# A change to a kernel

A Trainium2 kernel in raw Bass. Each change is traced through the code before it is run; then its result is given, and at the end why.

## The inputs

From the reference program:

~~~python
kernel_name = 'mk_perceiver_d1_seqx_r8_60ffd0'
~~~

The reference program's inputs, by name, type and shape:

~~~text
x: float32 [1, 128, 512]
ctx_4096: float32 [1, 2048, 512]
L0_xattn_Wq: float32 [1536, 512]
L0_xattn_Wk: float32 [384, 512]
L0_xattn_Wv: float32 [384, 512]
L0_xattn_Wo: float32 [512, 1536]
L0_attn_W_in: float32 [2048, 512]
L0_attn_conv_w: float32 [1024, 4]
L0_attn_conv_b: float32 [1024]
L0_attn_Wx: float32 [64, 1024]
L0_attn_dt_ln_w: float32 [32]
L0_attn_b_ln_w: float32 [16]
L0_attn_c_ln_w: float32 [16]
L0_attn_Wdt: float32 [1024, 32]
L0_attn_dt_bias: float32 [1024]
L0_attn_A: float32 [1024, 16]
L0_attn_D_param: float32 [1024]
L0_attn_W_out: float32 [512, 1024]
L0_ffn_gate_w: int32 [512, 1792]
L0_ffn_gate_z: int32 [4, 1792]
L0_ffn_gate_s: float32 [4, 1792]
L0_ffn_up_w: int32 [512, 1792]
L0_ffn_up_z: int32 [4, 1792]
L0_ffn_up_s: float32 [4, 1792]
L0_ffn_down_w: int32 [1792, 512]
L0_ffn_down_z: int32 [14, 512]
L0_ffn_down_s: float32 [14, 512]
~~~

## The kernel

This version passes the check below. Parts that the changes do not touch are left out, as marked.

~~~python
from contextlib import ExitStack
import concourse.bass as bass
from concourse import mybir
F32 = mybir.dt.float32
F32R = mybir.dt.float32r
I32 = mybir.dt.int32
ALU = mybir.AluOpType
ACT = mybir.ActivationFunctionType
AX_X = mybir.AxisListType.X
P = 128
T = 128
D = 512
KD = D // P
CTX = 2048
S = CTX + T
KV, G, HD = 4, 4, 96
HK = HD + 1
VW = HD + 2
CH = 256
NCH = 1 + CTX // CH
KT = S // P
NT = KV * KT
LAG = 4
NP = LAG + 1
DI = 1024
DT = DI // P
N = 16
CP = 12
R = 32
TAPS = 4
I = 1792
IT = I // P
GI = 4
ZC = 448
LATE = 8
FIRST = 8
CONV = ((0, 1), (2, 3), (4, 5), (6,), (7,))
SOFT = ((0, 2), (2, 4), (4, 8))
DT_B_C = ((0, R), (R, R + N), (R + N, R + 2 * N))
SCALE = float(HD) ** -0.5
LN_EPS = 1e-5
RMS_EPS = 1e-6
def chunk_cols(j):
    return (CTX, CTX + T) if j == 0 else ((j - 1) * CH, j * CH)
def build(nc, A, out):
    with ExitStack() as ctx:
        count = [0]
        def sem(name):
            return ctx.enter_context(nc.semaphore(name))
        def pair(name):
            return ctx.enter_context(nc.psum_tensor(name, [P, 1024], F32))
        def at(offset, name, shape, dt=F32):
            with ExitStack() as hold:
                if offset:
                    count[0] += 1
                    hold.enter_context(nc.sbuf_tensor(f"skip{count[0]}", [P, offset // 4], F32))
                return hold.enter_context(nc.sbuf_tensor(name, shape, dt))
        class Row:
            def __init__(self, start):
                self.at = start
# ... lines 61 to 70 left out
        ident = fixed.put("ident", [P, P])
        conv_w = fixed.put("conv_w", [P, DT, TAPS])
        conv_b = fixed.put("conv_b", [P, DT])
        a_par = fixed.put("a_par", [P, DT, N])
        d_par = fixed.put("d_par", [P, DT])
# ... lines 76 to 81 left out
        one = fixed.put("one", [P, 1])
        r_sum = fixed.put("r_sum", [P, G])
# ... lines 84 to 88 left out
        KH = keys.put("KH", [HK, KV, S], F32R)
        kl_at = keys.at
        KL = keys.put("KL", [HK, KV, S], F32R)
        vh_at = keys.at
        VH = keys.put("VH", [P, KV, KT, VW], F32R)
        vl_at = keys.at
        VL = keys.put("VL", [P, KV, KT, VW], F32R)
        q_at = keys.at
        QH = keys.put("QH", [HK, KV, G * T], F32R)
        QL = keys.put("QL", [HK, KV, G * T], F32R)
        r_at = keys.at
        proj = Row(r_at)
        WKH, WKL, WVH, WVL = [proj.put(n, [P, KD, KV * HD], F32R) for n in ("WKH", "WKL", "WVH", "WVL")]
        HH = [proj.put(f"HH{i}", [P, KD, CH], F32R) for i in range(2)]
        HL = [proj.put(f"HL{i}", [P, KD, CH], F32R) for i in range(2)]
        c_raw = [proj.put(f"c_raw{i}", [P, KD, CH]) for i in range(2)]
# ... lines 105 to 107 left out
        PH = [att.put(f"PH{i}", [P, G * T], F32R) for i in range(NP)]
        PL = [att.put(f"PL{i}", [P, G * T], F32R) for i in range(NP)]
        WO = [att.put(f"WO{i}", [HD, G, D]) for i in range(2)]
# ... lines 111 to 114 left out
        o_raw = att.put("o_raw", [HK, G * T])
        ZB = D * 4
        homes = [at(r_at, "rows_a", [P, 2, D], I32), at(zs, "rows_b", [P, 2, D], I32),
                 at(q_at, "rows_c", [P, 2, KV * G * T], I32), at(q_at + ZB, "rows_d", [P, 2, KV * G * T], I32)]
        homes += [at(vl_at + 2 * ZB * i, f"rows_late{i}", [P, 2, D], I32) for i in range(LATE - 2)]
        w_gate = at(k_at, "w_gate", [P, KD - 1, I])
        w_up = at(kl_at, "w_up", [P, KD - 1, I])
        last_row = (KD - 1) * I * 4
# ... lines 123 to 142 left out
        d_diag = at(kl_at + tail + D * 4, "d_diag", [P, DT, P])
# ... lines 144 to 158 left out
        banks = [pairs[i // 2][:, i % 2 * 512:(i % 2 + 1) * 512] for i in range(8)]
        aux = [[banks[4], banks[5]], [banks[6], banks[7]]]
        scores = [banks[0], banks[1], banks[3]]
        names = (
            "x_in wk_in wv_in wo_in0 wo_in1 wout_in winu_in wing_in wing_late wx_in par_in ctx_in0 ctx_in1 wq_in0 wq_in1 "
            "zs_in0 zs_in1 zs_in2 zs_in3 zs_in4 zs_in5 zs_in6 zs_in7 zs_in8 zs_in9 wgate_in wup_in wdn_in out_done "
            "consts pads stat_ok rstd_ok xn_ok wk_split wv_split ctx_split wraw_free wq_free raw_free "
            "kv_filled kv_high kv_free aux_filled0 aux_filled1 aux_free0 aux_free1 q_high xT_copy wk_high "
            "q_ok max_ok negmax_ok s_filled exp_ok pl_ok pv_ok head_done o_raw_ok x_acc ident_ok tail_ok conv_half "
            "deq_int deq_cast deq_sub deq_pool deq_dve nT_filled nT_act nT_dve u_filled g_filled conv_a conv_ok sil_a u_ok gsil_a gs_ok "
            "ssm_filled rms_ok spn_ok tr_filled dt_ok dt_one diag_ok delta_filled dl_a delta_ok du_ok "
            "bb_filled bb_act bb_dve zero_ok dA_ok dBu_dve dBu_pool scan_ok yc_ok yc_pool y_filled x_new y2_ok y2_used x2_ok "
# ... lines 171 to 174 left out
        aux_free = [q["aux_free0"], q["aux_free1"]]
        aux_items = []
        step_extra = {}
        def add_aux(item):
            aux_items.append(item)
# ... lines 180 to 205 left out
        for step in range(NT + LAG):
            for it in step_extra[step]:
                add_aux(it)
        add_aux(("sm", KV - 1))
        for half in range(2):
            add_aux(("pr", KV - 1, half))
        aux_index = {it: i for i, it in enumerate(aux_items)}
        def aux_of(item):
            i = aux_index[item]
            return i % 2, i // 2
        def projected(h):
            pair, k = aux_of(("pr", h, 1))
            return aux_filled[pair], k + 1
        def w_row(kind, g):
            if g == KD - 1:
                return (w_gate3 if kind == "gate" else w_up3)[:, :]
            return (w_gate if kind == "gate" else w_up)[:, g, :]
        def piece(kind, g, c):
            if kind == "down":
                return w_dn[:, g, :] if g < IT - 1 else w_dnx[:, 0, :]
            return w_row(kind, g)[:, c * ZC:(c + 1) * ZC]
        units = [(k, KD - 1, c) for k in ("gate", "up") for c in range(I // ZC)] + [u for h in range(KV) for u in units_of(h)]
        owner = [-1] * FIRST + [h for h in range(KV) for _ in units_of(h)]
        by_pool = len(units) - LATE
        slots = []
        for h, turn in ((-1, (0, 1)), (0, (0, 1, 2)), (1, (0, 1, 2, 3)), (2, (1, 2, 3))):
            slots += [turn[i % len(turn)] for i in range(owner[:by_pool].count(h))]
        slots += [1, 2] + list(range(4, LATE + 2))
        def rows_landed(u):
            return q[f"zs_in{slots[u]}"], 32 * slots[:u + 1].count(slots[u])
        def before_in_slot(u):
            return max((v for v in range(u) if slots[v] == slots[u]), default=None)
        def weights_landed(u):
            kind, g, _ = units[u]
            if kind == "down":
                return q["wdn_in"], 16 * (owner[u] + 1 if g < IT - 1 else KV + 1)
            return q["wgate_in" if kind == "gate" else "wup_in"], 16 * (1 + (g + 1) % KD)
        def zeros_at(u):
            return homes[slots[u]][:, 0, :]
        def scales_at(u):
            return homes[slots[u]][:, 1, :].bitcast(F32)
        def scaled_by_dve(u):
            return u >= by_pool and units[u][0] == "down"
        def scaled(u):
            n = sum(scaled_by_dve(i) for i in range(u + 1))
            return (q["deq_dve"], n) if scaled_by_dve(u) else (q["deq_pool"], u + 1 - n)
        def low_part(s):
            return q["pl_ok"], s + 1
        def u_bank(i):
            return banks[(0, 0, 1, 1, 6, 6, 7, 5)[i]]
        def bcast(k):
            return ((B_b if k < 4 else C_b)[:, 4 * (k % 4):4 * (k % 4) + 4, :],
                    banks[(0, 1, 4, 5)[k % 4]][:, :].rearrange("p (i t) -> p i t", i=4))
        def z_of(k):
            bank, col = ((5, 0), (6, 2 * T), (7, 0))[k]
            return banks[bank][:, col:col + (SOFT[k][1] - SOFT[k][0]) * T].rearrange("p (i t) -> p i t", t=T)
        def parts_before(i):
            return i + (i > 0)
        def decay(i, part):
            if i == 0:
                return dA0[:, part * N // 2:(part + 1) * N // 2, :]
            return pairs[2 * part][:, :].rearrange("p (n t) -> p n t", n=N // 2)
        block = ctx.enter_context(nc.Block())
        @block.sync
        def _(sp_q):
            def load(dst, src, s):
                sp_q.dma_start(dst, src).then_inc(q[s], 16)
# ... lines 273 to 278 left out
            for j in range(1, NCH):
                if nq < KV:
                    if nq < 2:
                        sp_q.wait_ge(q["wraw_free"], nq + 1)
                        sp_q.wait_ge(q["kv_filled"], 2 + nq)
                    else:
                        sp_q.wait_ge(q["wq_free"], nq - 1)
                    load(w_raw[nq % 2][:], A["wq"][:, :, nq * G * HD:(nq + 1) * G * HD], f"wq_in{nq % 2}")
                    nq += 1
                if j + 2 < NCH:
                    sp_q.wait_ge(q["raw_free"], j)
                    load(c_raw[(j + 1) % 2][:], A["ctx"][:, :, (j + 1) * CH:(j + 2) * CH], f"ctx_in{(j + 1) % 2}")
            load(conv_w[:], A["conv_w"], "par_in")
            load(conv_b[:], A["conv_b"], "par_in")
# ... lines 293 to 299 left out
            def load_unit():
                nonlocal unit
                former = before_in_slot(unit)
                if former is not None:
                    sp_q.wait_ge(*scaled(former))
                kind, g, c = units[unit]
                n = D if kind == "down" else ZC
                for dst, src in ((zeros_at(unit), A[kind + "_z"]), (scales_at(unit), A[kind + "_s"])):
                    load(dst[:, 0:n], src[g:g + 1, c * n:(c + 1) * n].to_broadcast([P, n]), f"zs_in{slots[unit]}")
                unit += 1
# ... lines 310 to 317 left out
            for h in range(KV):
# ... lines 319 to 336 left out
                if h + 2 < KV:
                    sp_q.wait_ge(*projected(h))
                    load(WO[h % 2][:], A["wo"][:, (h + 2) * G:(h + 3) * G, :], f"wo_in{h % 2}")
            sp_q.wait_ge(*projected(KV - 1))
            load(w_out[2][:], A["w_out"][:, 6:DT, :], "wout_in")
            load_unit()
            load_unit()
            sp_q.wait_ge(q["y_filled"], DT)
            sp_q.wait_ge(q["y2_ok"], DT)
            while unit < len(units):
                load_unit()
            sp_q.wait_ge(q["fin_ok"], 1)
            sp_q.dma_start(out, y_out[:]).then_inc(q["out_done"], 16)
            sp_q.wait_ge(q["out_done"], 16)
        @block.gpsimd
        def _(pool):
# ... lines 353 to 356 left out
            pool.memset(one[:], 1.0)
            pool.wait_ge(q["zero_ok"], 1)
            pool.affine_select(out=ident[:], in_=ident[:], compare_op=ALU.not_equal, fill=1.0, base=0,
                               pattern=[[-1, P]], channel_multiplier=1).then_inc(q["consts"], 1)
            pads = [(a[HD:HK, h, :], v) for a, v in ((KH, 1.0), (KL, 0.0)) for h in range(KV)]
            pads += [(QL[HD:HK, :, :], 0.0), (VH[:, :, :, HD:VW], 1.0), (VL[:, :, :, HD:VW], 0.0)]
            for j in range(1, NCH):
                b = (j - 1) % 2
                pool.wait_ge(q[f"ctx_in{b}"], 16 * ((j - 1) // 2 + 1))
                if j >= 2:
                    pool.wait_ge(q["kv_filled"], kv_items_upto(j - 2))
                    pool.tensor_scalar(HH[j % 2][:], c_raw[b][:], 1.0, None, ALU.mult).then_inc(q["ctx_split"], 1)
                pool.wait_ge(q["ctx_split"], 2 * j - 1)
                pool.tensor_tensor(HL[j % 2][:], c_raw[b][:], HH[j % 2][:].bitcast(F32),
                                   ALU.subtract).then_inc(q["ctx_split"], 1)
                pool.wait_ge(q["ctx_split"], 2 * j)
                pool.sem_inc(q["raw_free"], 1)
                if j >= 3:
                    for m in range(j - 3, j - 2 if j < NCH - 1 else len(pads)):
# ... lines 376 to 378 left out
            def dequantise(u):
                kind, g, c = units[u]
                pool.wait_ge(*weights_landed(u))
                pool.wait_ge(*rows_landed(u))
                w = piece(kind, g, c)
                n = D if kind == "down" else ZC
                pool.tensor_tensor(w.bitcast(I32), w.bitcast(I32), zeros_at(u)[:, 0:n],
                                   ALU.subtract).then_inc(q["deq_int"], 1)
                pool.wait_ge(q["deq_int"], u + 1)
                pool.tensor_copy(w, w.bitcast(I32)).then_inc(q["deq_cast"], 1)
                pool.wait_ge(q["deq_cast"], u + 1)
                pool.tensor_tensor(w, w, scales_at(u)[:, 0:n], ALU.mult).then_inc(q["deq_pool"], 1)
            for u in range(by_pool):
                dequantise(u)
            def outer(i):
                pool.wait_ge(q["du_ok"], 1 if i < 2 else 2 if i < 4 else 3)
                pool.tensor_tensor(dBu[i % 3][:], B_b[:], du[:, i:i + 1, :].to_broadcast([P, N, T]),
                                   ALU.mult).then_inc(q["dBu_pool"], 1)
            def share_of_c(i, lo, hi, scans):
                n = slice(lo, hi)
                pool.wait_ge(q["scan_ok"], 2 * i + scans)
                pool.tensor_tensor(dBu[i % 3][:, n, :], dBu[i % 3][:, n, :], C_b[:, n, :],
                                   ALU.mult).then_inc(q["yc_pool"], 1)
            pool.wait_ge(q["bb_dve"], 3)
            pool.wait_ge(q["bb_act"], 1)
# ... lines 404 to 412 left out
        def _(act):
            def rstd(src, dst, e, scale=1.0):
                act.activation(dst, src, ACT.Ln, bias=e, scale=scale).then_inc(q["act_seq"], 1)
                seq[0] += 1
                act.wait_ge(q["act_seq"], seq[0])
                return act.activation(dst, dst, ACT.Exp, scale=-0.5)
            seq = [0]
            def chain(ins):
                ins.then_inc(q["act_seq"], 1)
                seq[0] += 1
                act.wait_ge(q["act_seq"], seq[0])
            def take_nT(k):
                act.wait_ge(q["nT_filled"], 2 * k)
                act.activation(x_T[:, 0:KD // 2, :], banks[4][:, 0:2 * T].rearrange("p (k t) -> p k t", k=2),
                               ACT.Copy).then_inc(q["nT_act"], 1)
# ... lines 428 to 431 left out
            def evac_aux(item):
                pair, k = aux_of(item)
                act.wait_ge(aux_filled[pair], k + 1)
                src = aux[pair][0]
                if item[0] == "xT":
                    v = src[:, :].rearrange("p (k t) -> p k t", k=KD)
                    act.activation(x_nT[:], v, ACT.Copy).then_inc(q["xT_copy"], 1)
                    act.wait_ge(q["xT_copy"], 1)
                    act.sem_inc(aux_free[pair], 1)
                elif item[0] == "q":
                    for dst, v in query_moves(QH, src, item[1]):
                        last = act.activation(dst, v, ACT.Copy)
                    last.then_inc(q["q_high"], 1)
                elif item[0] == "nm":
                    act.activation(QH[HD:HK, item[1], :], src[HD:HK, :], ACT.Copy).then_inc(aux_free[pair], 1)
            evac_aux(("xT",))
            act.wait_ge(q["wk_in"], 16)
            for half in range(2):
                k = slice(KD // 2 * half, KD // 2 * (half + 1))
                act.activation(WKH[:, k, :], w_raw[0][:, k, :], ACT.Copy).then_inc(q["wk_high"], 1)
            act.wait_ge(q["ctx_in0"], 16)
            act.activation(HH[1][:], c_raw[0][:], ACT.Copy).then_inc(q["ctx_split"], 1)
            n = 0
            for j in range(NCH):
                lo, hi = chunk_cols(j)
                for part in range(kv_parts(j)):
                    act.wait_ge(q["kv_filled"], n + 1)
                    src = banks[n % 4]
                    if part < 2:
# ... lines 461 to 463 left out
                    else:
                        v = src[:, 0:KV * HD].rearrange("p (h d) -> p h d", h=KV)
                        act.activation(VH[:, :, lo // P + part - 2, 0:HD], v, ACT.Copy).then_inc(q["kv_high"], 1)
                    n += 1
                for item in pre[j]:
                    if item[0] in ("q", "nm"):
                        evac_aux(item)
            for s in range(NT + LAG):
                h, t = s // KT, s % KT
                if s < NT:
                    act.wait_ge(q["s_filled"], s + 1)
                    if s == 0:
                        act.wait_ge(q["kv_filled"], kv_items_upto(NCH - 1))
                    if s >= NP:
                        act.wait_ge(q["pv_ok"], s - LAG)
                    act.activation(PH[s % NP][:], scores[s % 3][:, :], ACT.Exp, scale=SCALE)
                    act.activation(scores[s % 3][:, :], scores[s % 3][:, :], ACT.Exp, scale=SCALE).then_inc(q["exp_ok"], 1)
                if s >= LAG and (s - LAG) % KT == KT - 1:
                    hd = (s - LAG) // KT
                    act.wait_ge(q["head_done"], hd + 1)
                    if hd >= 1:
                        act.wait_ge(*projected(hd - 1))
                    act.activation(o_raw[:], banks[2][0:HK, :], ACT.Copy).then_inc(q["o_raw_ok"], 1)
                    if hd == KV - 2:
                        act.dma_start(w_inu[:], A["w_in"][:, :, 0:DI]).then_inc(q["winu_in"], 16)
                    elif hd == KV - 1:
                        for dst, src, done in ((w_x[:], A["w_x"], "wx_in"),
# ... lines 491 to 497 left out
                for item in step_extra[s]:
                    if item[0] == "nm":
                        evac_aux(item)
            act.wait_ge(q["par_in"], 16 * 7)
            act.activation(conv_w[:], conv_w[:], ACT.Copy, scale=0.5)
            act.activation(conv_b[:], conv_b[:], ACT.Copy, scale=0.5).then_inc(q["conv_half"], 1)
            for i in range(DT):
                last = act.activation(d_diag[:, i, :], ident[:], ACT.Copy, scale=d_par[:, i:i + 1])
            last.then_inc(q["diag_ok"], 1)
            act.wait_ge(q["stat_ok"], 2)
            rstd(stats[:, 7:8], norm[:, 0:1], eps[:, 0:1]).then_inc(q["rstd_ok"], 1)
            take_nT(1)
            def sigmoid(dst, src):
                chain(act.activation(dst, src, ACT.Exp, scale=-1.0))
                chain(act.activation(dst, dst, ACT.Ln, bias=1.0))
                return act.activation(dst, dst, ACT.Exp, scale=-1.0)
# ... lines 514 to 527 left out
            def gate_sigmoid(half):
                act.wait_ge(q["g_filled"], half + 1)
                sigmoid(g_s[:, 4 * half:4 * half + 4, :],
                        banks[2 + half][:, :].rearrange("p (i t) -> p i t", i=4)).then_inc(q["gsil_a"], 1)
# ... lines 532 to 546 left out
            def take_bcast(k):
                act.wait_ge(q["bb_filled"], k + 1)
                dst, src = bcast(k)
                act.activation(dst, src, ACT.Copy).then_inc(q["bb_act"], 1)
# ... lines 551 to 594 left out
        def _(dve):
            seq = [0]
            def chain(ins):
                ins.then_inc(q["dve_seq"], 1)
                seq[0] += 1
                dve.wait_ge(q["dve_seq"], seq[0])
            def norm_rows(k):
                x = x_res[:, :] if k < 2 else banks[2][:, :]
                chain(dve.bn_stats(stats[:, 0:6], x))
                dve.bn_aggr(stats[:, 6:8], stats[:, 0:6]).then_inc(q["stat_ok"], 1)
                dve.wait_ge(q["stat_ok"], k + 1)
                dve.wait_ge(q["rstd_ok"], k + 1)
                for half in range(2):
                    c = slice(half * D // 2, (half + 1) * D // 2)
                    dve.tensor_scalar(x_n[:, c], x[:, c], stats[:, 6:7], norm[:, 0:1],
                                      ALU.subtract, ALU.mult).then_inc(q["xn_ok"], 1)
            def take_nT(k):
                dve.wait_ge(q["nT_filled"], 2 * k)
                dve.tensor_copy(x_T[:, KD // 2:, :], banks[5][:, 0:2 * T].rearrange("p (k t) -> p k t",
                                                                                    k=2)).then_inc(q["nT_dve"], 1)
# ... lines 615 to 617 left out
            dve.tensor_copy(ident_r[:], ident[:]).then_inc(q["ident_ok"], 1)
            def wk_low(half):
                k = slice(KD // 2 * half, KD // 2 * (half + 1))
                dve.wait_ge(q["wk_high"], half + 1)
                dve.tensor_tensor(WKL[:, k, :], w_raw[0][:, k, :], WKH[:, k, :].bitcast(F32),
                                  ALU.subtract).then_inc(q["wk_split"], 1)
            wk_low(0)
            wk_low(1)
            dve.wait_ge(q["wk_split"], 2)
            dve.sem_inc(q["wraw_free"], 1)
            dve.wait_ge(q["wv_in"], 16)
            chain(dve.tensor_copy(WVH[:], w_raw[1][:]))
# ... lines 630 to 632 left out
            def take_aux(item):
                pair, k = aux_of(item)
                a, b = aux[pair]
                if item[0] != "pr" or item[1] < KV - 1:
                    dve.wait_ge(aux_filled[pair], k + 1)
                if item[0] == "sm":
                    dve.reciprocal(r_sum[:], a[:, 0:G]).then_inc(aux_free[pair], 1)
                    dve.wait_ge(aux_free[pair], k + 1)
                elif item[0] == "pr":
                    for m, bk in enumerate((a, b)):
                        if item[1] == KV - 1 and m == 0:
                            dve.wait_ge(q["tail_ok"], item[2] + 1)
                        elif item[1] == KV - 1:
                            dve.wait_ge(aux_filled[pair], k + 1)
                        dve.scalar_tensor_tensor(x_res[:], bk[:, :], r_sum[:, 2 * item[2] + m:2 * item[2] + m + 1],
                                                 x_res[:], ALU.mult, ALU.add).then_inc(q["x_acc"], 1)
                        dve.wait_ge(q["x_acc"], G * item[1] + 2 * item[2] + m + 1)
                    dve.sem_inc(aux_free[pair], 1)
                elif item[0] == "q":
                    h = item[1]
                    dve.wait_ge(q["q_high"], h + 1)
                    for (dst, v), (high, _) in zip(query_moves(QL, a, h), query_moves(QH, a, h)):
                        last = dve.tensor_tensor(dst, v, high.bitcast(F32), ALU.subtract)
                    last.then_inc(aux_free[pair], 1)
                elif item[0] == "mx":
                    _, h, j = item
                    lo, hi = chunk_cols(j)
                    w = hi - lo
                    for m, bk in enumerate((a, b)):
                        last = dve.tensor_reduce(part_max[:, 2 * m:2 * m + 2, j],
                                                 bk[:, 0:2 * w].rearrange("p (g t) -> p g t", g=2), AX_X, ALU.max)
                    last.then_inc(aux_free[pair], 1)
                    if j == NCH - 1:
                        dve.wait_ge(aux_free[pair], k + 1)
                        dve.tensor_reduce(neg_max[:, HD + G * h:HD + G * (h + 1)], part_max[:], AX_X, ALU.max,
                                          negate=True).then_inc(q["max_ok"], 1)
                        dve.wait_ge(q["max_ok"], h + 1)
# ... lines 670 to 675 left out
            def take_bcast(k):
                dve.wait_ge(q["bb_filled"], k + 1)
                dst, src = bcast(k)
                dve.tensor_copy(dst, src).then_inc(q["bb_dve"], 1)
            def zero_unit():
                nonlocal unit
                kind, g, c = units[unit]
                dve.wait_ge(*weights_landed(unit))
                dve.wait_ge(*rows_landed(unit))
                w = piece(kind, g, c)
                n = D if kind == "down" else ZC
                dve.tensor_tensor(w, w.bitcast(I32), zeros_at(unit)[:, 0:n], ALU.subtract).then_inc(q["deq_sub"], 1)
                if scaled_by_dve(unit):
                    dve.wait_ge(q["deq_sub"], unit + 1 - by_pool)
                    dve.tensor_tensor(w, w, scales_at(unit)[:, 0:n], ALU.mult).then_inc(q["deq_dve"], 1)
                unit += 1
# ... lines 692 to 712 left out
            for s in range(NT + LAG):
# ... lines 714 to 717 left out
                if s < NT:
                    dve.wait_ge(q["exp_ok"], s + 1)
                    if s >= NP:
                        dve.wait_ge(q["pv_ok"], s - LAG)
                    dve.tensor_tensor(PL[s % NP][:], scores[s % 3][:, :], PH[s % NP][:].bitcast(F32),
                                      ALU.subtract).then_inc(q["pl_ok"], 1)
            take_aux(("sm", KV - 1))
            take_aux(("pr", KV - 1, 0))
            take_aux(("pr", KV - 1, 1))
            norm_rows(1)
            take_nT(1)
            dve.memset(dt_t[R:R + 1, :], 1.0).then_inc(q["dt_one"], 1)
            dve.memset(dA0[:, :, 0:1], 0.0).then_inc(q["zero_ok"], 1)
            for p in range(len(CONV) + 1):
                if p < len(CONV):
# ... lines 733 to 764 left out
            def grow(i, half):
                n = slice(half * N // 2, (half + 1) * N // 2)
                dve.tensor_tensor(dBu[i][:, n, :], B_b[:, n, :], du[:, i:i + 1, :].to_broadcast([P, N // 2, T]),
                                  ALU.mult).then_inc(q["dBu_dve"], 1)
# ... lines 769 to 787 left out
            def times_c(i, lo, hi, scans):
                n = slice(lo, hi)
                dve.wait_ge(q["scan_ok"], 2 * i + scans)
                dve.tensor_tensor(dBu[i % 3][:, n, :], dBu[i % 3][:, n, :], C_b[:, n, :], ALU.mult).then_inc(q["yc_ok"], 1)
# ... lines 792 to 829 left out
            for m in range(ffn_groups()):
                n = min(GI, IT - GI * m) * T
                dve.wait_ge(q["fs_a"], m + 1)
                hs = h_T[:, GI * m:GI * m + n // T, :].rearrange("p i t -> p (i t)")
                chain(dve.scalar_tensor_tensor(f_sig[m % 2][:, 0:n], f_sig[m % 2][:, 0:n], 1.0, banks[2 * (m % 2)][:, 0:n],
                                               ALU.add, ALU.mult))
                for _ in range(2 if m < ffn_groups() - 1 else 0):
                    zero_unit()
                dve.wait_ge(q["up_filled"], m + 1)
                dve.scalar_tensor_tensor(hs, f_sig[m % 2][:, 0:n], 0.5, banks[2 * (m % 2) + 1][:, 0:n],
                                         ALU.mult, ALU.mult).then_inc(q["h_part"], 1)
            dve.wait_ge(q["down_filled"], 1)
            dve.wait_ge(q["x_new"], 1)
            dve.tensor_tensor(y_out[:], banks[5][:, :], x_res[:], ALU.add).then_inc(q["fin_ok"], 1)
        @block.tensor
        def _(pe):
            def mm3(dst, wh, wl, xh, xl, start, stop):
                pe.matmul(dst, wh, xh, start=start, stop=False)
                pe.matmul(dst, wh, xl, start=False, stop=False)
                return pe.matmul(dst, wl, xh, start=False, stop=stop)
            def hold_clock(n):
                for _ in range(n):
                    pe.matmul(banks[0][:, 0:P], ident[:], ident[:], start=True, stop=True)
            def start_aux(item):
                pair, k = aux_of(item)
                if k >= 1:
                    pe.wait_ge(aux_free[pair], k)
                a, b = aux[pair]
                if item[0] == "xT":
                    pe.wait_ge(q["consts"], 1)
                    for k4 in range(KD):
                        pe.wait_ge(q["xn_ok"], 1 + k4 // 2)
                        last = pe.transpose(a[:, k4 * T:(k4 + 1) * T], x_n[:, k4 * P:(k4 + 1) * P], ident[:])
                elif item[0] == "q":
                    h = item[1]
                    pe.wait_ge(q["xT_copy"], 1)
                    pe.wait_ge(q[f"wq_in{h % 2}"], 16 * (h // 2 + 1))
                    for m in range(G * HD // P):
                        for k4 in range(KD):
                            last = pe.matmul(a[:, m * T:(m + 1) * T], w_raw[h % 2][:, k4, m * P:(m + 1) * P],
                                             x_nT[:, k4, :], start=(k4 == 0), stop=(k4 == KD - 1))
                elif item[0] == "mx":
                    _, h, j = item
                    lo, hi = chunk_cols(j)
                    if h == 0:
                        pe.wait_ge(q["kv_high"], kv_items_upto(j - 1) + 1)
                    pe.wait_ge(q["q_high"], h + 1)
                    for g in range(G):
                        bk = (a, b)[g // 2]
                        w = hi - lo
                        last = pe.matmul(bk[:, (g % 2) * w:(g % 2 + 1) * w], QH[0:HD, h, g * T:(g + 1) * T],
                                         KH[0:HD, h, lo:hi], start=True, stop=True)
                elif item[0] == "nm":
                    h = item[1]
                    pe.wait_ge(q["max_ok"], h + 1)
                    pe.wait_ge(q["ident_ok"], 1)
                    for g in range(G):
                        c = G * h + g
                        last = pe.matmul(a[0:HK, g * T:(g + 1) * T], neg_max[:, c:c + HK], ident_r[:],
                                         start=True, stop=True)
                elif item[0] == "sm":
                    h = item[1]
                    pe.wait_ge(q["o_raw_ok"], h + 1)
                    for g in range(G):
                        last = pe.transpose(a[:, g:g + 1], o_raw[HD:HK, g * T:(g + 1) * T], one[HD:HK, :])
                elif item[0] == "pr":
                    _, h, half = item
                    if half == 0:
                        pe.wait_ge(q[f"wo_in{h % 2}"], 16 * (h // 2 + 1))
                    for m, bk in enumerate((a, b)):
                        g = 2 * half + m
                        last = pe.matmul(bk[:, :], o_raw[0:HD, g * T:(g + 1) * T], WO[h % 2][:, g, :],
                                         start=True, stop=True)
                        if h == KV - 1 and m == 0:
                            last.then_inc(q["tail_ok"], 1)
                last.then_inc(aux_filled[pair], 1)
                if item[0] == "q" and item[1] + 2 < KV:
                    pe.wait_ge(aux_filled[pair], aux_of(item)[1] + 1)
                    pe.sem_inc(q["wq_free"], 1)
            start_aux(("xT",))
            n = 0
            for j in range(NCH):
                lo, hi = chunk_cols(j)
# ... lines 913 to 915 left out
                    pe.wait_ge(q["xT_copy"], 1)
                    pe.wait_ge(q["wk_in"], 16)
                else:
                    pe.wait_ge(q["ctx_split"], 2 * j)
                for part in range(kv_parts(j)):
                    if n >= 4:
                        pe.wait_ge(q["kv_free"], n - 3)
# ... lines 923 to 955 left out
            for s in range(NT + LAG):
# ... lines 957 to 969 left out
                if 0 <= v < NT:
                    hd, t = v // KT, v % KT
                    pe.wait_ge(*low_part(v))
                    if t == 0 and hd >= 1:
                        pe.wait_ge(q["o_raw_ok"], hd)
                    last = mm3(banks[2][0:HK, :], VH[:, hd, t, 0:HK], VL[:, hd, t, 0:HK],
                               PH[v % NP][:], PL[v % NP][:], t == 0, t == KT - 1)
                    last.then_inc(q["pv_ok"], 1)
                    if t == KT - 1:
                        pe.wait_ge(q["pv_ok"], v + 1)
                        pe.sem_inc(q["head_done"], 1)
            hold_clock(3)
            start_aux(("sm", KV - 1))
            start_aux(("pr", KV - 1, 0))
            start_aux(("pr", KV - 1, 1))
            hold_clock(11)
            def transposes(k):
                for k4 in range(KD):
                    pe.wait_ge(q["xn_ok"], 2 * k + 1 + k4 // 2)
                    last = pe.transpose(banks[4 + k4 // 2][:, k4 % 2 * T:(k4 % 2 + 1) * T],
                                        x_n[:, k4 * P:(k4 + 1) * P], ident[:])
                    if k4 % 2 == 1:
                        last.then_inc(q["nT_filled"], 1)
            def half_ready(k, k4):
                pe.wait_ge(q[("nT_act", "nT_dve")[k4 // 2]], k)
            transposes(1)
            pe.wait_ge(q["winu_in"], 16)
            for i in range(DT):
                for k4 in range(KD):
                    if i == 0:
                        half_ready(1, k4)
                    last = pe.matmul(u_bank(i)[:, (i % 2) * T:(i % 2 + 1) * T], w_inu[:, k4, i * P:(i + 1) * P],
# ... lines 1002 to 1126 left out
def ffn_groups():
    return (IT + GI - 1) // GI
def kv_parts(j):
    return 3 if j == 0 else 2 + CH // P
# ... lines 1131 to 1141 left out
def query_moves(dst, src, h):
# ... lines 1143 to 1158 left out
    return [(dst[d:d + n, h, g * T:(g + 1) * T], src[p:p + n, m * T:(m + 1) * T]) for g, d, m, p, n in whole]
def kv_items_upto(j):
    return sum(kv_parts(i) for i in range(j + 1))
def down_tiles(h):
    lo = (h * KT * VW) // D
    hi = ((h + 1) * KT * VW) // D
    return lo, (IT if h == KV - 1 else hi)
def units_of(h):
    u = [(k, h, c) for k in ("gate", "up") for c in range(I // ZC) if h < KD - 1]
    lo, hi = down_tiles(h)
    return u + [("down", i, 0) for i in range(lo, hi)]
def kernel(**inputs):
    import numpy as np
    import concourse.bacc as bacc
    from concourse.bass_utils import run_bass_kernel_spmd
    def rows(a, parts=P):
        return np.ascontiguousarray(a.reshape(-1, parts, a.shape[-1]).transpose(1, 0, 2))
    v = {k: np.asarray(a) for k, a in inputs.items()}
    m = {k[8:] if k.startswith("L0_attn_") else k: a for k, a in v.items()}
    third = HD // (KV - 1)
    k_rows = [r for h in range(KV - 1) for r in (*range(h * HD, (h + 1) * HD),
                                                 *range((KV - 1) * HD + h * third, (KV - 1) * HD + (h + 1) * third))]
    data = {
        "x": v["x"][0],
        "ctx": rows(v["ctx_4096"][0].T),
        "wq": rows(v["L0_xattn_Wq"].T),
        "wk": rows(v["L0_xattn_Wk"][k_rows].T),
        "wv": rows(v["L0_xattn_Wv"].T),
        "wo": rows(v["L0_xattn_Wo"].T, HD),
        "w_in": rows(m["W_in"].T),
        "conv_w": rows(m["conv_w"]),
        "conv_b": m["conv_b"].reshape(DT, P).T,
        "a": rows(m["A"]),
        "d": m["D_param"].reshape(DT, P).T,
        "ln_dt": m["dt_ln_w"].reshape(1, R),
        "ln_b": m["b_ln_w"].reshape(1, N),
        "ln_c": m["c_ln_w"].reshape(1, N),
        "w_x": rows(m["Wx"].T),
        "w_dt": m["Wdt"].T,
        "dt_bias": m["dt_bias"].reshape(1, DI),
        "w_out": rows(m["W_out"].T),
        "gate_w": rows(v["L0_ffn_gate_w"]),
        "up_w": rows(v["L0_ffn_up_w"]),
        "down_w": rows(v["L0_ffn_down_w"]),
        "gate_z": v["L0_ffn_gate_z"], "gate_s": v["L0_ffn_gate_s"],
        "up_z": v["L0_ffn_up_z"], "up_s": v["L0_ffn_up_s"],
        "down_z": v["L0_ffn_down_z"], "down_s": v["L0_ffn_down_s"],
    }
    nc = bacc.Bacc("TRN2", target_bir_lowering=False, num_devices=1)
    arrays, aps = {}, {}
    for name, a in data.items():
        a = np.ascontiguousarray(a)
        arrays["in_" + name] = a
        aps[name] = nc.dram_tensor("in_" + name, a.shape, mybir.dt.from_np(a.dtype), kind="ExternalInput").ap()
    out = nc.dram_tensor("y", (T, D), F32, kind="ExternalOutput").ap()
    build(nc, aps, out)
    r = run_bass_kernel_spmd(nc, [arrays], core_ids=[0])
    return r.results[0]["y"].reshape(1, T, D)
~~~

## The check

Each version is built for the chip and then run in the instruction-level simulator with its race detector on. The run must end, and the outputs must be finite and agree with the reference within bounds. A version can fail by a data race, a semaphore race, a deadlock, NaN or inf, wrong values, a read of memory that it has not written, or a refusal by the build. The simulator fills memory that was never written with NaN and refuses most reads of bytes that still belong to an earlier tile.

## Change 1, to the kernel above

~~~diff
--- before.py
+++ after.py
@@ -32,9 +32,10 @@
 IT = I // P
 GI = 4
 ZC = 448
-LATE = 8
+LATE = 14
 FIRST = 8
-CONV = ((0, 1), (2, 3), (4, 5), (6,), (7,))
+QUIET = -1
+CONV = ((0,), (1,), (2, 3), (4, 5), (6,), (7,))
 SOFT = ((0, 2), (2, 4), (4, 8))
 DT_B_C = ((0, R), (R, R + N), (R + N, R + 2 * N))
 SCALE = float(HD) ** -0.5
@@ -116,7 +117,9 @@
         ZB = D * 4
         homes = [at(r_at, "rows_a", [P, 2, D], I32), at(zs, "rows_b", [P, 2, D], I32),
                  at(q_at, "rows_c", [P, 2, KV * G * T], I32), at(q_at + ZB, "rows_d", [P, 2, KV * G * T], I32)]
-        homes += [at(vl_at + 2 * ZB * i, f"rows_late{i}", [P, 2, D], I32) for i in range(LATE - 2)]
+        scan_at = r_at + 2048 + 2 * N * T * 4
+        homes += [at(scan_at + 2 * ZB * i, f"rows_early{i}", [P, 2, D], I32) for i in range(4)]
+        homes += [at(vl_at + 2 * ZB * i, f"rows_late{i}", [P, 2, D], I32) for i in range(6)]
         w_gate = at(k_at, "w_gate", [P, KD - 1, I])
         w_up = at(kl_at, "w_up", [P, KD - 1, I])
         last_row = (KD - 1) * I * 4
@@ -159,12 +162,14 @@
         banks = [pairs[i // 2][:, i % 2 * 512:(i % 2 + 1) * 512] for i in range(8)]
         aux = [[banks[4], banks[5]], [banks[6], banks[7]]]
         scores = [banks[0], banks[1], banks[3]]
+        rest = scores[NT % 3]
+        HALF = G * T // 2
         names = (
             "x_in wk_in wv_in wo_in0 wo_in1 wout_in winu_in wing_in wing_late wx_in par_in ctx_in0 ctx_in1 wq_in0 wq_in1 "
-            "zs_in0 zs_in1 zs_in2 zs_in3 zs_in4 zs_in5 zs_in6 zs_in7 zs_in8 zs_in9 wgate_in wup_in wdn_in out_done "
+            "zs_in0 zs_in1 zs_in2 zs_in3 zs_in4 zs_in5 zs_in6 zs_in7 zs_in8 zs_in9 zs_in10 zs_in11 zs_in12 zs_in13 wgate_in wup_in wdn_in out_done "
             "consts pads stat_ok rstd_ok xn_ok wk_split wv_split ctx_split wraw_free wq_free raw_free "
             "kv_filled kv_high kv_free aux_filled0 aux_filled1 aux_free0 aux_free1 q_high xT_copy wk_high "
-            "q_ok max_ok negmax_ok s_filled exp_ok pl_ok pv_ok head_done o_raw_ok x_acc ident_ok tail_ok conv_half "
+            "q_ok max_ok negmax_ok s_filled exp_ok pl_ok pv_ok head_done o_raw_ok half_done rest_done o_rest x_acc ident_ok first_high first_low tail_ok conv_half "
             "deq_int deq_cast deq_sub deq_pool deq_dve nT_filled nT_act nT_dve u_filled g_filled conv_a conv_ok sil_a u_ok gsil_a gs_ok "
             "ssm_filled rms_ok spn_ok tr_filled dt_ok dt_one diag_ok delta_filled dl_a delta_ok du_ok "
             "bb_filled bb_act bb_dve zero_ok dA_ok dBu_dve dBu_pool scan_ok yc_ok yc_pool y_filled x_new y2_ok y2_used x2_ok "
@@ -206,8 +211,8 @@
         for step in range(NT + LAG):
             for it in step_extra[step]:
                 add_aux(it)
-        add_aux(("sm", KV - 1))
         for half in range(2):
+            add_aux(("sum", half))
             add_aux(("pr", KV - 1, half))
         aux_index = {it: i for i, it in enumerate(aux_items)}
         def aux_of(item):
@@ -224,13 +229,14 @@
             if kind == "down":
                 return w_dn[:, g, :] if g < IT - 1 else w_dnx[:, 0, :]
             return w_row(kind, g)[:, c * ZC:(c + 1) * ZC]
-        units = [(k, KD - 1, c) for k in ("gate", "up") for c in range(I // ZC)] + [u for h in range(KV) for u in units_of(h)]
-        owner = [-1] * FIRST + [h for h in range(KV) for _ in units_of(h)]
+        rows_of = [(k, g, c) for g in (KD - 1, *range(KD - 1)) for k in ("gate", "up") for c in range(I // ZC)]
+        units = rows_of + [("down", i, 0) for i in range(IT)]
+        owner = [-1] * FIRST + [g for _, g, _ in rows_of[FIRST:]] + [h for h in range(KV) for _ in range(*down_tiles(h))]
         by_pool = len(units) - LATE
         slots = []
         for h, turn in ((-1, (0, 1)), (0, (0, 1, 2)), (1, (0, 1, 2, 3)), (2, (1, 2, 3))):
             slots += [turn[i % len(turn)] for i in range(owner[:by_pool].count(h))]
-        slots += [1, 2] + list(range(4, LATE + 2))
+        slots += [1, 2] + list(range(4, 14)) + [1, 2]
         def rows_landed(u):
             return q[f"zs_in{slots[u]}"], 32 * slots[:u + 1].count(slots[u])
         def before_in_slot(u):
@@ -252,7 +258,7 @@
         def low_part(s):
             return q["pl_ok"], s + 1
         def u_bank(i):
-            return banks[(0, 0, 1, 1, 6, 6, 7, 5)[i]]
+            return banks[(0, 1, 6, 6, 7, 7, 0, 5)[i]]
         def bcast(k):
             return ((B_b if k < 4 else C_b)[:, 4 * (k % 4):4 * (k % 4) + 4, :],
                     banks[(0, 1, 4, 5)[k % 4]][:, :].rearrange("p (i t) -> p i t", i=4))
@@ -286,7 +292,7 @@
                     load(w_raw[nq % 2][:], A["wq"][:, :, nq * G * HD:(nq + 1) * G * HD], f"wq_in{nq % 2}")
                     nq += 1
                 if j + 2 < NCH:
-                    sp_q.wait_ge(q["raw_free"], j)
+                    sp_q.wait_ge(*((q["first_low"], 1) if j == 1 else (q["raw_free"], j - 1)))
                     load(c_raw[(j + 1) % 2][:], A["ctx"][:, :, (j + 1) * CH:(j + 2) * CH], f"ctx_in{(j + 1) % 2}")
             load(conv_w[:], A["conv_w"], "par_in")
             load(conv_b[:], A["conv_b"], "par_in")
@@ -341,6 +347,12 @@
             load(w_out[2][:], A["w_out"][:, 6:DT, :], "wout_in")
             load_unit()
             load_unit()
+            sp_q.wait_ge(q["delta_ok"], len(SOFT))
+            sp_q.wait_ge(q["dA_ok"], 4)
+            sp_q.wait_ge(q["zero_ok"], 2)
+            sp_q.wait_ge(q["scan_ok"], 2)
+            for _ in range(4):
+                load_unit()
             sp_q.wait_ge(q["y_filled"], DT)
             sp_q.wait_ge(q["y2_ok"], DT)
             while unit < len(units):
@@ -360,16 +372,15 @@
                                pattern=[[-1, P]], channel_multiplier=1).then_inc(q["consts"], 1)
             pads = [(a[HD:HK, h, :], v) for a, v in ((KH, 1.0), (KL, 0.0)) for h in range(KV)]
             pads += [(QL[HD:HK, :, :], 0.0), (VH[:, :, :, HD:VW], 1.0), (VL[:, :, :, HD:VW], 0.0)]
-            for j in range(1, NCH):
+            for j in range(2, NCH):
                 b = (j - 1) % 2
                 pool.wait_ge(q[f"ctx_in{b}"], 16 * ((j - 1) // 2 + 1))
-                if j >= 2:
-                    pool.wait_ge(q["kv_filled"], kv_items_upto(j - 2))
-                    pool.tensor_scalar(HH[j % 2][:], c_raw[b][:], 1.0, None, ALU.mult).then_inc(q["ctx_split"], 1)
-                pool.wait_ge(q["ctx_split"], 2 * j - 1)
+                pool.wait_ge(q["kv_filled"], kv_items_upto(j - 2))
+                pool.tensor_scalar(HH[j % 2][:], c_raw[b][:], 1.0, None, ALU.mult).then_inc(q["ctx_split"], 1)
+                pool.wait_ge(q["ctx_split"], 2 * j - 3)
                 pool.tensor_tensor(HL[j % 2][:], c_raw[b][:], HH[j % 2][:].bitcast(F32),
                                    ALU.subtract).then_inc(q["ctx_split"], 1)
-                pool.wait_ge(q["ctx_split"], 2 * j)
+                pool.wait_ge(q["ctx_split"], 2 * j - 2)
                 pool.sem_inc(q["raw_free"], 1)
                 if j >= 3:
                     for m in range(j - 3, j - 2 if j < NCH - 1 else len(pads)):
@@ -389,7 +400,13 @@
                 pool.wait_ge(q["deq_cast"], u + 1)
                 pool.tensor_tensor(w, w, scales_at(u)[:, 0:n], ALU.mult).then_inc(q["deq_pool"], 1)
             for u in range(by_pool):
+                if u == QUIET:
+                    pool.wait_ge(q["xn_ok"], 4)
                 dequantise(u)
+            pool.wait_ge(q["head_done"], KV)
+            for i in range(DT):
+                last = pool.tensor_scalar(d_diag[:, i, :], ident[:], d_par[:, i:i + 1], None, ALU.mult)
+            last.then_inc(q["diag_ok"], 1)
             def outer(i):
                 pool.wait_ge(q["du_ok"], 1 if i < 2 else 2 if i < 4 else 3)
                 pool.tensor_tensor(dBu[i % 3][:], B_b[:], du[:, i:i + 1, :].to_broadcast([P, N, T]),
@@ -450,7 +467,7 @@
                 k = slice(KD // 2 * half, KD // 2 * (half + 1))
                 act.activation(WKH[:, k, :], w_raw[0][:, k, :], ACT.Copy).then_inc(q["wk_high"], 1)
             act.wait_ge(q["ctx_in0"], 16)
-            act.activation(HH[1][:], c_raw[0][:], ACT.Copy).then_inc(q["ctx_split"], 1)
+            act.activation(HH[1][:], c_raw[0][:], ACT.Copy).then_inc(q["first_high"], 1)
             n = 0
             for j in range(NCH):
                 lo, hi = chunk_cols(j)
@@ -468,6 +485,9 @@
                 for item in pre[j]:
                     if item[0] in ("q", "nm"):
                         evac_aux(item)
+            act.wait_ge(q["par_in"], 16 * 7)
+            act.activation(conv_w[:], conv_w[:], ACT.Copy, scale=0.5)
+            act.activation(conv_b[:], conv_b[:], ACT.Copy, scale=0.5).then_inc(q["conv_half"], 1)
             for s in range(NT + LAG):
                 h, t = s // KT, s % KT
                 if s < NT:
@@ -480,10 +500,12 @@
                     act.activation(scores[s % 3][:, :], scores[s % 3][:, :], ACT.Exp, scale=SCALE).then_inc(q["exp_ok"], 1)
                 if s >= LAG and (s - LAG) % KT == KT - 1:
                     hd = (s - LAG) // KT
-                    act.wait_ge(q["head_done"], hd + 1)
+                    act.wait_ge(*((q["head_done"], hd + 1) if hd < KV - 1 else (q["half_done"], 1)))
                     if hd >= 1:
                         act.wait_ge(*projected(hd - 1))
                     act.activation(o_raw[:], banks[2][0:HK, :], ACT.Copy).then_inc(q["o_raw_ok"], 1)
+                    if hd == KV - 1:
+                        act.wait_ge(q["head_done"], KV)
                     if hd == KV - 2:
                         act.dma_start(w_inu[:], A["w_in"][:, :, 0:DI]).then_inc(q["winu_in"], 16)
                     elif hd == KV - 1:
@@ -498,12 +520,6 @@
                 for item in step_extra[s]:
                     if item[0] == "nm":
                         evac_aux(item)
-            act.wait_ge(q["par_in"], 16 * 7)
-            act.activation(conv_w[:], conv_w[:], ACT.Copy, scale=0.5)
-            act.activation(conv_b[:], conv_b[:], ACT.Copy, scale=0.5).then_inc(q["conv_half"], 1)
-            for i in range(DT):
-                last = act.activation(d_diag[:, i, :], ident[:], ACT.Copy, scale=d_par[:, i:i + 1])
-            last.then_inc(q["diag_ok"], 1)
             act.wait_ge(q["stat_ok"], 2)
             rstd(stats[:, 7:8], norm[:, 0:1], eps[:, 0:1]).then_inc(q["rstd_ok"], 1)
             take_nT(1)
@@ -623,6 +639,8 @@
                                   ALU.subtract).then_inc(q["wk_split"], 1)
             wk_low(0)
             wk_low(1)
+            dve.wait_ge(q["first_high"], 1)
+            dve.tensor_tensor(HL[1][:], c_raw[0][:], HH[1][:].bitcast(F32), ALU.subtract).then_inc(q["first_low"], 1)
             dve.wait_ge(q["wk_split"], 2)
             dve.sem_inc(q["wraw_free"], 1)
             dve.wait_ge(q["wv_in"], 16)
@@ -637,6 +655,10 @@
                     dve.wait_ge(aux_filled[pair], k + 1)
                 if item[0] == "sm":
                     dve.reciprocal(r_sum[:], a[:, 0:G]).then_inc(aux_free[pair], 1)
+                    dve.wait_ge(aux_free[pair], k + 1)
+                elif item[0] == "sum":
+                    g = slice(G // 2 * item[1], G // 2 * (item[1] + 1))
+                    dve.reciprocal(r_sum[:, g], a[:, g]).then_inc(aux_free[pair], 1)
                     dve.wait_ge(aux_free[pair], k + 1)
                 elif item[0] == "pr":
                     for m, bk in enumerate((a, b)):
@@ -721,9 +743,12 @@
                         dve.wait_ge(q["pv_ok"], s - LAG)
                     dve.tensor_tensor(PL[s % NP][:], scores[s % 3][:, :], PH[s % NP][:].bitcast(F32),
                                       ALU.subtract).then_inc(q["pl_ok"], 1)
-            take_aux(("sm", KV - 1))
-            take_aux(("pr", KV - 1, 0))
-            take_aux(("pr", KV - 1, 1))
+            dve.wait_ge(q["o_raw_ok"], KV)
+            dve.wait_ge(q["rest_done"], 1)
+            dve.tensor_tensor(o_raw[:, HALF:], o_raw[:, HALF:], rest[0:HK, 0:HALF], ALU.add).then_inc(q["o_rest"], 1)
+            for half in range(2):
+                take_aux(("sum", half))
+                take_aux(("pr", KV - 1, half))
             norm_rows(1)
             take_nT(1)
             dve.memset(dt_t[R:R + 1, :], 1.0).then_inc(q["dt_one"], 1)
@@ -833,7 +858,7 @@
                 hs = h_T[:, GI * m:GI * m + n // T, :].rearrange("p i t -> p (i t)")
                 chain(dve.scalar_tensor_tensor(f_sig[m % 2][:, 0:n], f_sig[m % 2][:, 0:n], 1.0, banks[2 * (m % 2)][:, 0:n],
                                                ALU.add, ALU.mult))
-                for _ in range(2 if m < ffn_groups() - 1 else 0):
+                for _ in range(4 if m < ffn_groups() - 1 else 0):
                     zero_unit()
                 dve.wait_ge(q["up_filled"], m + 1)
                 dve.scalar_tensor_tensor(hs, f_sig[m % 2][:, 0:n], 0.5, banks[2 * (m % 2) + 1][:, 0:n],
@@ -892,6 +917,10 @@
                     pe.wait_ge(q["o_raw_ok"], h + 1)
                     for g in range(G):
                         last = pe.transpose(a[:, g:g + 1], o_raw[HD:HK, g * T:(g + 1) * T], one[HD:HK, :])
+                elif item[0] == "sum":
+                    pe.wait_ge(*((q["o_rest"], 1) if item[1] else (q["o_raw_ok"], KV)))
+                    for g in range(G // 2 * item[1], G // 2 * (item[1] + 1)):
+                        last = pe.transpose(a[:, g:g + 1], o_raw[HD:HK, g * T:(g + 1) * T], one[HD:HK, :])
                 elif item[0] == "pr":
                     _, h, half = item
                     if half == 0:
@@ -906,6 +935,8 @@
                 if item[0] == "q" and item[1] + 2 < KV:
                     pe.wait_ge(aux_filled[pair], aux_of(item)[1] + 1)
                     pe.sem_inc(q["wq_free"], 1)
+            pe.wait_ge(q["consts"], 1)
+            hold_clock(9)
             start_aux(("xT",))
             n = 0
             for j in range(NCH):
@@ -916,7 +947,7 @@
                     pe.wait_ge(q["xT_copy"], 1)
                     pe.wait_ge(q["wk_in"], 16)
                 else:
-                    pe.wait_ge(q["ctx_split"], 2 * j)
+                    pe.wait_ge(*((q["first_low"], 1) if j == 1 else (q["ctx_split"], 2 * j - 2)))
                 for part in range(kv_parts(j)):
                     if n >= 4:
                         pe.wait_ge(q["kv_free"], n - 3)
@@ -972,19 +1003,32 @@
                     pe.wait_ge(*low_part(v))
                     if t == 0 and hd >= 1:
                         pe.wait_ge(q["o_raw_ok"], hd)
+                    if v >= NT - 2:
+                        last = mm3(banks[2][0:HK, 0:HALF], VH[:, hd, t, 0:HK], VL[:, hd, t, 0:HK],
+                                   PH[v % NP][:, 0:HALF], PL[v % NP][:, 0:HALF], False, t == KT - 1)
+                        if t == KT - 1:
+                            last.then_inc(q["half_done"], 1)
+                            for u in (t - 1, t):
+                                last = mm3(rest[0:HK, 0:HALF], VH[:, hd, u, 0:HK], VL[:, hd, u, 0:HK],
+                                           PH[(v - t + u) % NP][:, HALF:], PL[(v - t + u) % NP][:, HALF:], u < t, u == t)
+                            last.then_inc(q["rest_done"], 1)
+                            pe.wait_ge(q["rest_done"], 1)
+                            pe.sem_inc(q["head_done"], 1)
+                        continue
                     last = mm3(banks[2][0:HK, :], VH[:, hd, t, 0:HK], VL[:, hd, t, 0:HK],
                                PH[v % NP][:], PL[v % NP][:], t == 0, t == KT - 1)
                     last.then_inc(q["pv_ok"], 1)
                     if t == KT - 1:
                         pe.wait_ge(q["pv_ok"], v + 1)
                         pe.sem_inc(q["head_done"], 1)
-            hold_clock(3)
-            start_aux(("sm", KV - 1))
-            start_aux(("pr", KV - 1, 0))
-            start_aux(("pr", KV - 1, 1))
-            hold_clock(11)
-            def transposes(k):
+            for half in range(2):
+                start_aux(("sum", half))
+                start_aux(("pr", KV - 1, half))
+            hold_clock(13)
+            def transposes(k, fillers=0):
                 for k4 in range(KD):
+                    if k4 == KD // 2:
+                        hold_clock(fillers)
                     pe.wait_ge(q["xn_ok"], 2 * k + 1 + k4 // 2)
                     last = pe.transpose(banks[4 + k4 // 2][:, k4 % 2 * T:(k4 % 2 + 1) * T],
                                         x_n[:, k4 * P:(k4 + 1) * P], ident[:])
@@ -992,9 +1036,12 @@
                         last.then_inc(q["nT_filled"], 1)
             def half_ready(k, k4):
                 pe.wait_ge(q[("nT_act", "nT_dve")[k4 // 2]], k)
-            transposes(1)
+            transposes(1, 2)
+            hold_clock(2)
             pe.wait_ge(q["winu_in"], 16)
             for i in range(DT):
+                if i == 6:
+                    pe.wait_ge(q["conv_ok"], 1)
                 for k4 in range(KD):
                     if i == 0:
                         half_ready(1, k4)
@@ -1163,10 +1210,6 @@
     lo = (h * KT * VW) // D
     hi = ((h + 1) * KT * VW) // D
     return lo, (IT if h == KV - 1 else hi)
-def units_of(h):
-    u = [(k, h, c) for k in ("gate", "up") for c in range(I // ZC) if h < KD - 1]
-    lo, hi = down_tiles(h)
-    return u + [("down", i, 0) for i in range(lo, hi)]
 def kernel(**inputs):
     import numpy as np
     import concourse.bacc as bacc
~~~

### Trace

**Step 1, the hunks in order.**
- Constants: LATE 8→14, QUIET=-1, CONV has six groups instead of five.
- homes: four rows_early at scan_at, six rows_late at vl_at, so 14 homes.
- New names: rest, HALF=256, and semaphores zs_in10..13, half_done, rest_done, o_rest, first_high, first_low.
- aux_items tail: sum0, pr0, sum1, pr1 replaces sm, pr0, pr1.
- units, owner and slots are reordered; u_bank is remapped.
- Sync: c_raw reload waits, and four early unit loads behind four waits.
- Pool: the split loop starts at j=2, and d_diag moves here from ScalarE.
- ScalarE: first_high, conv scaling before the attention loop, half_done for the last head.
- DVE: first_low, the "sum" item, the o_rest add, four zero_units per group.
- PE: consts wait plus hold_clock(9), split last two PV steps, new tail order, conv_ok wait at i=6.

**Step 2, chunk split counts.** Pool at j=2 increments ctx_split to 1, waits 2j-3=1, increments to 2, and waits 2j-2=2. At j=8 the waits are 13 and 14. PE waits 2j-2 for j≥2 and `first_low` 1 for j=1. raw_free is 1 after j=2 and 7 after j=8. Sync at j=1 reloads c_raw[0] after first_low, whose DVE read waited first_high. Sync at j=2 reloads c_raw[1] after raw_free 1, which is chunk 2 split. At j=6 it waits raw_free 5, chunk 6, and again reloads c_raw[1]. HL[1] is rewritten by Pool at j=3 only after kv_filled reaches kv_items_upto(1), whose matmuls followed first_low. Could an unseen wait ask raw_free for 8 or ctx_split for 16? The lines after the load loop are partly left out; no printed line does.

**Step 3, cycle at startup.** ScalarE issues both WKH halves before first_high; DVE does wk_low(0), wk_low(1), then HL[1]. No backward wait. PE waits consts 1, which needs Pool's affine_select and zero_ok 1, neither dependent on PE. hold_clock writes bank 0 before any KV item, same engine, reading an ident already filled.

**Step 4, conv scaling moved.** `act.wait_ge(q["par_in"], 16 * 7)` now stands before the exps. Sync issues conv_w and conv_b straight after the chunk loop; the other loads are left out. The chunk loop needs only wq_free, raw_free and kv_filled, none of which depends on the exps. No cycle among printed lines.

**Step 5, units.** rows_of has 4·2·4=32 entries, plus 14 down, giving 46; by_pool=32. owner[:32] holds 8 each of -1, 0, 1, 2. slots: 32, then 2+10+2=14, total 46. down_tiles gives 0-3, 3-6, 6-9, 9-14, so owner also has 46. All late units are "down", so deq_sub's `unit + 1 - by_pool` runs 1..14. FFN calls: four groups, three with four calls, 12. The old code had 6 there for LATE=8, so two calls are in left-out lines; 12+2=14. That agrees.

**Step 6, slot reuse.** Units 32, 33 use slots 1, 2. Units 34..37 use 4..7, 38..43 use 8..13, and 44, 45 use 1, 2. load_unit for 44 waits scaled(32)=deq_dve 1, which DVE supplies before needing 44. Slot semaphores: 44 expects another 32 on zs_in1, and the former's consumer has finished before the new DMA starts, so the counts cannot mix. What else lies in rows_b and rows_c late, and what lies at scan_at, is in left-out layout lines. The four waits (delta_ok 3, dA_ok 4, zero_ok 2, scan_ok 2) are all reachable: scan_ok gets two per i, and dA0's memset is the printed DVE zero_ok increment. This stays open only in the unseen part.

**Step 7, last two PV steps.** NT=68 and 68%3=2, so rest is banks[3]. Last user of bank 3 among scores: s=65. PE waits pl_ok 68 at v=67, so ScalarE and DVE reads of it are done. v=66 and 67 add columns 0:256 to bank 2 with start=False. For u=15, mm3 has start=True on rest; for u=16, start=False and stop=True. The PH indices are 66%5=1 and 67%5=2, both still live since no exp follows s=67. Columns 256: of bank 2 hold t=0..14, rest holds t=15, 16: the sum is complete.

**Step 8, reading bank 2 early.** half_done sits on the last bank-2 matmul. Matmuls complete in program order, as the Trainium skill's TensorE page states, so every bank-2 write has landed. PE then writes bank 3 while ScalarE reads bank 2: different banks. Columns 256: never get stop=True; the Trainium skill's PSUM page says that hardware allows a synchronised read of a partial sum and that last_mm has no observable effect on hardware.

**Step 9, missing pv_ok.** v=66, 67 no longer increment pv_ok; its final value is 66. Printed waits: ScalarE and DVE at s≤67 want at most 63. head_done comes from sem_inc after rest_done 1. Printed waits therefore close.

**Step 10, o_raw and the tail.** DVE adds into o_raw[:,256:] after o_raw_ok 4 and rest_done 1, with one PSUM input, legal. PE's sum0 and pr0 read columns 0:256 only. sum1 waits o_rest, and pr1 follows it on PE. Both sums share a pair, both pr the other. PE waits aux_free before reuse; DVE frees sum0 after its reciprocal and pr0 after x_acc. tail_ok guards m=0 at counts 1, 2. r_sum columns 2:4 are written before pr1, with a completion wait.

**Step 11, d_diag on Pool.** Does Pool know d_par landed? head_done 4 comes after pl_ok 68, after exps, which ScalarE issued after par_in 112. The same head_done covers KL reads. tensor_scalar with a [P,1] scalar is all SBUF. DVE and PE do not need diag_ok before head_done, so no cycle.

**Step 12, u banks.** Tile 0 is bank 0 col 0, 1 bank 1, 2-3 bank 6, 4-5 bank 7, 6 bank 0 col 0 again, 7 bank 5. PE waits conv_ok 1 before tile 6. conv_ok's producer and ScalarE's conv reads are left out; by name it ends group 0. Apart from bank 0, which that wait guards, no two CONV groups share a bank, so a filled group is not read while PE writes that bank. Aux banks 6, 7 were read before x_acc and xn_ok. hold_clock in bank 0 precedes tile 0; bank 0 scores were consumed by pl_ok 68.

**Step 13, weighing.** No printed line breaks. The riskiest visible access is the write of rest in bank 3, closed by `pe.wait_ge(*low_part(v))`; next is the o_raw add, closed by the o_rest wait. The remaining risk is the rows_early overlay and later use of rows_b and rows_c, whose neighbours are not printed; a fault there would most likely be a race. The forecast is a pass.

Verdict before the run: it passes the check (chance of passing: 72 in 100).

### Result

The version passed the check.

## Why change 1 passed

A near version failed with a data race:

~~~text
RaceCondition: Single-core race (core 0)
WRITE(d_diag) without proper synchronization with prior op READ(KL) which is PE instruction #1090, but this WRITE is only synchronized with PE instructions through #1051.
Prior Instruction I-3561 :  PE Matmult out=[dt.float32@bank0_set:[[1024, 128], [1, 512]]] in=[dt.float32r@QH_set+1536:[[2048, 97], [1, 512]], dt.float32r@KL_set+7680:[[8704, 97], [1, 128]]] start_tensor_calc=False stop_tensor_calc=True tile_size=(128, 128) tile_position=(0, 0)  update:S[s_filled]++1
[cut]
~~~

From that version to this one:

~~~diff
--- before.py
+++ after.py
@@ -404,4 +404,5 @@
                     pool.wait_ge(q["xn_ok"], 4)
                 dequantise(u)
+            pool.wait_ge(q["head_done"], KV)
             for i in range(DT):
                 last = pool.tensor_scalar(d_diag[:, i, :], ident[:], d_par[:, i:i + 1], None, ALU.mult)
~~~

`d_diag` is placed by `at(kl_at + tail + D * 4, ...)`, over bytes of `KL`, and score matmuls read `KL` until the end of attention. This change moves its writes from ScalarE to Pool, which can finish `dequantise` earlier.

What keeps it right is `pool.wait_ge(q["head_done"], KV)`. PE raises the fourth `head_done` only after `pe.wait_ge(q["rest_done"], 1)`. That increment rides on PE's last attention matmul. The Trainium skill's TensorE page states that matmuls complete in program order, so all `KL` reads are over.

The near version lacks just that line. Its message names the pair: the Pool WRITE(d_diag), synchronized with PE only through #1051, against READ(KL) at #1090, whose update is `s_filled`. The operand `KL_set+7680` is head 3 (3·2176 = 6528) plus 1152, tile 9, so step 60. Pool's remaining waits did not reach that far.

In the kernel before the change the writes stood on ScalarE after the attention loop, behind `act.wait_ge(q["head_done"], hd + 1)` with hd = 3. The deciding rule, that a write into reused bytes must be ordered after their last read, comes from the message and the code. Chip behaviour is not run.

The trace in hindsight. The forecast was right. Step 11 decided it: "The same head_done covers KL reads", though it spent one clause on it and did not spell out the overlay or the completion order on PE. One sentence of step 4 is false: it says that the chunk loop on Sync needs only `wq_free`, `raw_free` and `kv_filled`, but the printed loop also waits for `wraw_free` and, at j = 1, for `first_low`. DVE raises both without waiting for the exps of the attention loop, so the conclusion of step 4 stands. Step 13 ranked the write of `rest` as riskiest and did not list `d_diag`; the near run shows that one missing wait there is a race. Steps 2, 3, 4, 5, 6, 11 and 12 rested partly on left-out lines. The pass settles for the simulator the doubts of step 6 about the `rows_early` overlay and the reuse of slots 1 and 2, and step 12's unseen producer of `conv_ok`.

To carry over. When writes into a buffer laid over another tensor move to a different engine, check that the new engine itself waits for the last reader of the old tensor, since the former engine's waits do not move with the instruction.
